# Conditional LoRA projection, four mixture-of-experts rounds and a gated feed-forward network

A Trainium2 kernel in raw Bass, and a series of changes to it. Each change is traced through the code, then its result is given.

The kernel holds 2048 tokens as four chunks of 512 columns on 128 partitions and splits most matmul operands into a float32r high part and a low remainder. A conditioning stage merges low-rank weights for each batch, four rounds of 16 expert steps update `cur`, and a gated feed-forward network behind a language projection fills `x0`, which is stored to `out_t`. The Tensor engine fills eight PSUM banks in the order of `round_steps` and `FFN_UNITS`; Scalar applies activations and makes high parts, Vector does gating, sums and low parts, Pool shares the subtractions, and Sync moves data. Each engine runs its own program, and counting semaphores such as `h_done`, `g_done`, `hi_done`, `lo_done`, `y_done` and `add_done` order every reuse of a bank or a buffer slot. The weight low parts enter the feed-forward matmuls only when `inexact` is not zero.

## The inputs

The reference program's inputs, by name, type and shape:

~~~text
x: float32 [8, 256, 128]
itok_B_0_7: int32 [8]
itok_B_0_3: int32 [8]
L0_cond_wi: float32 [512, 128]
L0_cond_wo: float32 [128, 512]
L0_cond_common_wi_a: float32 [16, 128]
L0_cond_common_wi_b: float32 [512, 16]
L0_cond_common_wo_a: float32 [16, 512]
L0_cond_common_wo_b: float32 [128, 16]
L0_cond_experts_wi_a: float32 [8, 16, 128]
L0_cond_experts_wi_b: float32 [8, 512, 16]
L0_cond_experts_wo_a: float32 [8, 16, 512]
L0_cond_experts_wo_b: float32 [8, 128, 16]
L0_ffn_Wg: float32 [4, 128, 4]
L0_ffn_bg: float32 [4, 4]
L0_ffn_W1: float32 [4, 128, 512]
L0_ffn_b1: float32 [4, 512]
L0_ffn_W2: float32 [4, 512, 128]
L0_ffn_b2: float32 [4, 128]
L1_cond_lora_A: float32 [4, 16, 128]
L1_cond_lora_B: float32 [4, 128, 16]
L1_cond_lang_embed: float32 [4, 128]
L1_ffn_w1_w: float32 [512, 128]
L1_ffn_w1_s: float32 [512]
L1_ffn_w2_w: float32 [512, 128]
L1_ffn_w2_s: float32 [512]
L1_ffn_h1_w: float32 [512, 512]
L1_ffn_h1_s: float32 [512]
L1_ffn_h2_w: float32 [512, 512]
L1_ffn_h2_s: float32 [512]
L1_ffn_w3_w: float32 [128, 512]
L1_ffn_w3_s: float32 [128]
~~~

## The kernel

This version passes the check below. Parts that the changes do not touch are left out, as marked.

~~~python
from contextlib import ExitStack
import concourse.bass as bass
from concourse import mybir
ACT = mybir.ActivationFunctionType
ALU = mybir.AluOpType
AX_X = mybir.AxisListType.X
F32 = mybir.dt.float32
F32R = mybir.dt.float32r
I32 = mybir.dt.int32
P = 128
BATCHES, SEQ, D = 8, 256, 128
TOKENS = BATCHES * SEQ
CHUNK = 512
CHUNKS = TOKENS // CHUNK
PER_CHUNK = CHUNK // SEQ
F = 512
FC = F // P
RANK = 16
LORA_EXPERTS, LANGS = 8, 4
COND_ALPHA = 2.0
EXPERTS, ROUNDS = 4, 4
STEPS = CHUNKS * EXPERTS
BLOCKS = CHUNK // P
EARLY = 6
AHEAD = 4
LORA_W = D + F + F + D
MOE_AT = {0: [0], 1: [1], 2: [2], 3: [3], 4: [4], 5: [5], 6: [6, 7]}
FFN_PIECES = 3 + 2 * FC
WARM = 11
RING = 6
MOE_PIECES = 2 * EXPERTS * F // F
V_B1, V_B2, V_S1, V_S2, V_H1, V_H2, V_S3, V_WG = 0, 16, 20, 24, 28, 32, 36, 37
V_N = V_WG + ROUNDS * EXPERTS
MERGES = 2 * BATCHES + 2
Y_COND = BATCHES
Y_MOE = Y_COND + ROUNDS * STEPS
ADD0 = 2
ADD_MOE = ADD0 + ROUNDS * STEPS
LO_MOE = 2 * ROUNDS * STEPS
Z_ALL = 2 * CHUNKS
GATE_OPS = 11
GATED, H1, H2, W3, PROJECT, MIXTURE = range(6)
FFN_UNITS = ([(GATED, 0, 0), (GATED, 0, 1), (MIXTURE, CHUNKS - 1, 0), (GATED, 0, 2), (GATED, 0, 3)]
             + [(GATED, c, f) for c in range(1, CHUNKS - 1) for f in range(FC)]
             + [(PROJECT, CHUNKS - 1, 0), (H1, 0, 0), (H1, 0, 1), (GATED, CHUNKS - 1, 0), (GATED, CHUNKS - 1, 1),
                (H1, 0, 2), (GATED, CHUNKS - 1, 2), (GATED, CHUNKS - 1, 3), (H1, 0, 3)]
             + [(H1, c, o) for c in range(1, CHUNKS) for o in range(FC)]
             + [(H2, 0, o) for o in range(FC)]
             + [u for c in range(1, CHUNKS) for u in [(H2, c, o) for o in range(FC)] + [(W3, c - 1, 0)]]
             + [(W3, CHUNKS - 1, 0)])
FFN_STAGES = ([(GATED, c) for c in range(CHUNKS - 1)] + [(PROJECT, CHUNKS - 1), (GATED, CHUNKS - 1)]
              + [(H1, c) for c in range(CHUNKS)] + [(H2, 0)]
              + [u for c in range(1, CHUNKS) for u in [(H2, c), (W3, c - 1)]] + [(W3, CHUNKS - 1)])
SLOTS = 5
def hidden_at(kind, c):
    return CHUNKS * kind + c
def wide_at(kind, c):
    return CHUNKS * (kind - H1) + c
def adaln_ffn(nc, x_t, batch_ids, cond_base, lora_all, lang_lora, lang_embed,
              moe_w, vecs, gate_bias, ffn_w, out_t):
    ctx = ExitStack()
    with ctx:
        def sb(name, shape, dt):
            return ctx.enter_context(nc.sbuf_tensor(name, shape, dt))
        def sem(name):
            return ctx.enter_context(nc.semaphore(name))
# ... lines 67 to 105 left out
        cw_row = sb("cw_row", [EXPERTS * BLOCKS, P], F32)
        cw_dram = nc.dram_tensor("cw_dram", [2, EXPERTS * CHUNK], F32).ap()
        base = cur[:, CHUNKS - 2:CHUNKS, :]
        lora = stage[:, 0:2 * LORA_W].rearrange("p (h n) -> p h n", h=2)
        lang_f = [at.rearrange("p h (b n) -> p (h b) n", n=2 * D) for at in (act_out[:, 0, :, :], prod[:])]
        merged = act_out[:, 1, :, :]
        mer_hi = ffn_hi[:, 0:2 * AHEAD, :].rearrange("p (b m) f -> p b m f", m=2)
        mer_lo = ffn_lo[:, 0:2 * AHEAD, :].rearrange("p (b m) f -> p b m f", m=2)
        moe_raw = cw_all[:].rearrange("p s e t -> p s (e t)")
        silu = stage[:, 0:FC * CHUNK].rearrange("p (f t) -> p f t", t=CHUNK)
        ffn_raw = stage[:].rearrange("p (i f) -> p i f", f=F)
        bank = ctx.enter_context(nc.psum_tensor("bank", [P, 8, CHUNK], F32))
        MERGE, GATE, LAST = 6, 7, 1
        x_in = [sem(f"x_in{c}") for c in range(CHUNKS)]
        ids_in, base_in, lang_in, small_in = (sem(n) for n in ("ids_in", "base_in", "lang_in", "small_in"))
        lora_in = [sem(f"lora_in{b}") for b in range(BATCHES)]
        moe_in = [sem(f"moe_in{i}") for i in range(4)]
        ffn_in = [sem(f"ffn_in{i}") for i in range(2)]
        const_done = sem("const_done")
        x0_hi, x0_split = sem("x0_hi"), sem("x0_split")
        merge_done = sem("merge_done")
        merge_free = sem("merge_free")
# ... lines 128 to 150 left out
        low_done = [sem(f"low_done{i}") for i in range(2)]
        out_done = sem("out_done")
        block = ctx.enter_context(nc.Block())
        def lora_rows(b):
            return slice(32 * (b % 4), 32 * (b % 4) + 2 * RANK)
        def merge_bank(m):
            return GATE if m < EARLY and m % 2 == 1 else MERGE
        def project_bank(c):
            return LAST if c == CHUNKS - 1 else GATE
        def out_bank(c):
            return FC - 1 + FC * (c % 2)
        def l1_hidden(parts, mixture, t):
            if t % SLOTS < 3:
                return parts[:, t % SLOTS, :, :]
            return mixture[:, t % SLOTS - 3, :].rearrange("p (i t) -> p i t", t=CHUNK)
        def batch_cols(b):
            return slice(SEQ * (b % PER_CHUNK), SEQ * (b % PER_CHUNK) + SEQ)
        @block.sync
        def _(sp):
            sp.dma_start(ids[:], batch_ids).then_inc(ids_in, 16)
            sp.dma_start(x0[:, 0, :], x_t[:, 0:CHUNK]).then_inc(x_in[0], 16)
            sp.dma_start(base, cond_base).then_inc(base_in, 16)
            sp.wait_ge(ids_in, 16)
            for b in range(BATCHES):
# ... lines 175 to 177 left out
                if b % 2 == 1 and b // 2 + 1 < CHUNKS:
                    c = b // 2 + 1
                    sp.dma_start(x0[:, c, :], x_t[:, c * CHUNK:(c + 1) * CHUNK]).then_inc(x_in[c], 16)
            sp.dma_start(vec[:], vecs).then_inc(small_in, 16)
            sp.dma_start(gbias[:], gate_bias.to_broadcast([P, ROUNDS * EXPERTS])).then_inc(small_in, 16)
            for b in range(BATCHES):
                e = sp.value_load(ids[0:1, BATCHES + b:BATCHES + b + 1], min_val=0, max_val=LANGS - 1)
# ... lines 185 to 188 left out
            def store_gate(slot, copied, read, stored):
                sp.wait_ge(cw_copied, copied)
                if read is not None:
                    sp.wait_ge(cw_ready[slot], read)
                sp.dma_start(cw_dram[slot:slot + 1, :].rearrange("s (r t) -> (s r) t", t=P), cw_row[:])\
                  .then_inc(cw_stored, 16)
                sp.wait_ge(cw_stored, stored)
            def broadcast_gate(slot):
                sp.dma_start(cw_all[:, slot, :, :].rearrange("p e t -> p (e t)"),
                             cw_dram[slot:slot + 1, :].to_broadcast([P, EXPERTS * CHUNK])).then_inc(cw_ready[slot], 16)
            for slot in range(2):
                store_gate(slot, slot + 1, None, 16 * slot + 16)
# ... lines 201 to 203 left out
            with sp.Fori(1, ROUNDS * CHUNKS // 2) as pair:
# ... lines 205 to 207 left out
                for slot, (copied, stored, gated) in enumerate(counts):
                    store_gate(slot, copied, read, stored)
                    sp.wait_ge(add_done, gated)
                    broadcast_gate(slot)
            for c in range(CHUNKS):
                sp.wait_ge(evac_done, Z_ALL + c + 1)
                sp.dma_start(out_t[:, c * CHUNK:(c + 1) * CHUNK], x0[:, c, :]).then_inc(out_done, 16)
            sp.wait_ge(out_done, 16 * CHUNKS)
        @block.gpsimd
        def _(pool):
            pool.memset(ident[:], 0.0).then_inc(const_done, 1)
            pool.memset(upper[:], 1.0).then_inc(const_done, 1)
            for i in range(EXPERTS):
                pool.memset(need[:, i:i + 1], 2.0 - i).then_inc(const_done, 1)
            pool.wait_ge(const_done, 2 + EXPERTS)
            pool.affine_select(out=ident[:], in_=ident[:], compare_op=ALU.not_equal, fill=1.0, base=0,
                               pattern=[[-1, P]], channel_multiplier=1).then_inc(const_done, 1)
            pool.affine_select(out=upper[:], in_=upper[:], compare_op=ALU.is_gt, fill=0.0, base=0,
                               pattern=[[-1, EXPERTS], [1, EXPERTS]], channel_multiplier=0).then_inc(const_done, 1)
            for b in range(-1, BATCHES):
                for m in range(2 * b + 5 if b >= 0 else 0, min(2 * b + 7, 2 * BATCHES)):
                    pool.wait_ge(mer_hi_done, m + 1)
                    pool.tensor_tensor(mer_lo[:, m // 2 % AHEAD, m % 2, :], merged[:, m % 2, :],
                                       mer_hi[:, m // 2 % AHEAD, m % 2, :].bitcast(F32), ALU.subtract)\
                        .then_inc(mer_lo_done, 1)
                for i in MOE_AT.get(b, ()):
                    piece = slice((i % EXPERTS) * F, (i % EXPERTS + 1) * F)
                    pool.wait_ge(moe_hi_done, i + 1)
                    pool.tensor_tensor(moe_lo[:, i // EXPERTS, piece], moe_raw[:, i // EXPERTS, piece],
                                       moe_hi[:, i // EXPERTS, piece].bitcast(F32), ALU.subtract)\
                        .then_inc(moe_lo_done, 1)
            def residual(c):
                pool.wait_ge(logit_done, CHUNKS * (ROUNDS - 1) + c + 1)
                pool.wait_ge(xs_done, CHUNKS * (ROUNDS - 1) + c + 1)
                pool.tensor_tensor(cur[:, c, :], cur[:, c, :], x0[:, c, :], ALU.add).then_inc(res_done, 1)
            pool.wait_ge(merge_done, MERGES)
            pool.dma_start(ffn_raw, ffn_w[:, 0:RING, :]).then_inc(ffn_in[0], 16)
            for c in range(CHUNKS - 1):
                residual(c)
            for i in range(FFN_PIECES):
                if i == 2:
                    residual(CHUNKS - 1)
                if i == FFN_PIECES - RING:
                    pool.wait_ge(ffn_lo_done, i)
                    pool.dma_start(ffn_raw[:, 0:i, :], ffn_w[:, RING:FFN_PIECES, :]).then_inc(ffn_in[1], 16)
                pool.wait_ge(ffn_hi_done, i + 1)
                pool.tensor_tensor(ffn_lo[:, i, :], ffn_raw[:, i % RING, :], ffn_hi[:, i, :].bitcast(F32),
                                   ALU.subtract).then_inc(ffn_lo_done, 1)
            pool.wait_ge(low_max_done, FFN_PIECES + 1)
            pool.partition_all_reduce(low_any[:], low_row[:], P, bass.bass_isa.ReduceOp.max).then_inc(low_any_done, 1)
            for c in range(CHUNKS):
                t = hidden_at(GATED, c)
                pool.wait_ge(hi_done, LO_MOE + 2 * t + 1)
                pool.tensor_tensor(l1_hidden(hid_lo, moe_lo, t)[:, 0:2, :], act_out[:, 0, :, :],
                                   l1_hidden(hid_hi, moe_hi, t)[:, 0:2, :].bitcast(F32), ALU.subtract)\
                    .then_inc(low_done[0], 1)
        @block.tensor
        def _(pe):
            def product(out, w_hi, w_lo, r_hi, r_lo, start, stop):
                pe.matmul(out, w_hi, r_hi, start=start, stop=False)
                mm = pe.matmul(out, w_hi, r_lo, start=False, stop=stop and w_lo is None)
                if w_lo is None:
                    return mm
                return pe.matmul(out, w_lo, r_hi, start=False, stop=stop)
# ... lines 272 to 319 left out
            def logits(c, rnd):
                for t in range(BLOCKS):
                    mm = pe.matmul(bank[:, GATE, t * EXPERTS:(t + 1) * EXPERTS], cur[:, c, t * P:(t + 1) * P],
                                   vec[:, bass.ds(V_WG + EXPERTS * rnd, EXPERTS)], start=True, stop=True)
                mm.then_inc(logit_done, 1)
            def turn_gate(q):
                pe.wait_ge(cw_done, q + 1)
                pe.transpose(bank[0:EXPERTS * BLOCKS, GATE, P:2 * P], cw_tok[:].rearrange("p e t -> p (e t)"),
                             ident[:]).then_inc(cw_turned, 1)
            def expert_in(n, s, rnd):
# ... lines 330 to 332 left out
                for f in range(FC):
# ... lines 334 to 336 left out
                    product(bank[:, f, :], moe_hi[:, 0, w], moe_lo[:, 0, w], xhi[:, c, :], xlo[:, c, :],
                            True, True).then_inc(h_done, 1)
            def expert_out(n, s):
                e = s % EXPERTS
                pe.wait_ge(add_done, n + 1)
                for fc in range(FC):
                    if fc % 2 == 0:
                        pe.wait_ge(lo_done, 2 * n + fc // 2 + 1)
                    w = slice(e * F + fc * D, e * F + (fc + 1) * D)
                    mm = product(bank[:, 4 + s % 2, :], moe_hi[:, 1, w], moe_lo[:, 1, w],
                                 hid_hi[:, s % 2, fc, :], hid_lo[:, s % 2, fc, :], fc == 0, fc == FC - 1)
                mm.then_inc(y_done, 1)
            def project(c):
                pe.wait_ge(xs_done, CHUNKS * ROUNDS + c + 1)
                if c == 0:
                    pe.wait_ge(cw_copied, CHUNKS * ROUNDS)
                    pe.wait_ge(merge_free, MERGES)
                elif c < CHUNKS - 1:
                    pe.wait_ge(evac_done, 2 * c)
                else:
                    pe.wait_ge(add_done, ADD_MOE + FC * (c - 1) + LAST // 2 + 1)
                for j in range(PER_CHUNK):
                    b, t = PER_CHUNK * c + j, slice(j * SEQ, (j + 1) * SEQ)
                    mm = product(bank[:, project_bank(c), t], lang_hi[:, b, :], lang_lo[:, b, :], xhi[:, c, t], xlo[:, c, t],
                                 True, True)
                mm.then_inc(proj_done, 1)
            def round_steps(rnd, last):
                for s in range(STEPS):
                    n = STEPS * rnd + s
                    if s < STEPS - 1:
                        expert_in(n + 1, s + 1, rnd)
                    elif not last:
                        expert_in(n + 1, 0, rnd + 1)
                    c = s // EXPERTS - 1
                    if s == 1:
                        pe.wait_ge(add_done, ADD0 + STEPS * rnd)
                        pe.wait_ge(cw_copied, CHUNKS * rnd + CHUNKS - 1)
                        logits(CHUNKS - 1, rnd)
                    elif s % EXPERTS == 1:
                        if last:
                            project(c)
                        else:
                            pe.wait_ge(add_done, ADD0 + n - 1)
                            pe.wait_ge(cw_copied, CHUNKS * (rnd + 1) + c)
                            logits(c, rnd + 1)
                    if last and s == STEPS - 1:
                        return
                    if last and s == STEPS - 2:
                        pe.wait_ge(low_any_done, 1)
                        pe.reg_load(inexact, low_any[0:1, 0:1].bitcast(I32))
                    expert_out(n, s)
                    if s == 3:
                        turn_gate(CHUNKS * rnd + CHUNKS - 1)
                    elif s % EXPERTS == 3 and not last:
                        turn_gate(CHUNKS * (rnd + 1) + c)
            inexact = pe.alloc_register("inexact")
            pe.wait_ge(const_done, 4 + EXPERTS)
# ... lines 394 to 416 left out
                    merge(2 * b + 7)
            pe.wait_ge(moe_lo_done, MOE_PIECES)
            pe.wait_ge(relu_lo, BATCHES)
            expert_in(0, 0, 0)
            turn_gate(CHUNKS - 2)
            with pe.Fori(0, ROUNDS - 1) as rnd:
                round_steps(rnd, False)
            round_steps(ROUNDS - 1, True)
            def gated(c, f, w_lo):
                at = 2 * f
                if c == 0:
                    if f == 0:
                        pe.wait_ge(evac_done, Z_ALL - 2)
                    if f < 2:
                        pe.wait_ge(g_done, FC * (ROUNDS * STEPS - 1) + 2 * f + 2)
                    elif f == 2:
                        pe.wait_ge(add_done, ADD_MOE)
                elif c < CHUNKS - 1:
                    pe.wait_ge(add_done, ADD_MOE + FC * (c - 1) + f + 1)
                else:
                    at = FC + 2 * (f % 2)
                    if f == 0:
                        pe.wait_ge(evac_done, Z_ALL)
                    pe.wait_ge(add_done, ADD_MOE + FC * c + f - 1)
                w = slice(f * P, (f + 1) * P)
                product(bank[:, at, :], ffn_hi[:, 0, w], w_lo and ffn_lo[:, 0, w], xhi[:, c, :], xlo[:, c, :], True, True)
                product(bank[:, at + 1, :], ffn_hi[:, 1, w], w_lo and ffn_lo[:, 1, w], xhi[:, c, :], xlo[:, c, :],
                        True, True).then_inc(gated_done, 1)
            def contract(out, piece, w, t, w_lo):
                for i in range(FC):
                    if i % 2 == 0:
                        pe.wait_ge(low_done[i // 2], t + 1)
                    at, cols = piece(i, w)
                    mm = product(out, ffn_hi[:, at, cols], w_lo and ffn_lo[:, at, cols],
                                 l1_hidden(hid_hi, moe_hi, t)[:, i, :], l1_hidden(hid_lo, moe_lo, t)[:, i, :],
                                 i == 0, i == FC - 1)
                return mm
            def wide(kind, c, o, w_lo):
                at = wide_at(kind, c)
                if at == 0:
                    pe.wait_ge(add_done, ADD_MOE + FC * (CHUNKS - 2) + o // 2 + 1)
                    if o == LAST:
                        pe.wait_ge(evac_done, Z_ALL)
                elif at == 1:
                    pe.wait_ge(add_done, ADD_MOE + FC * (CHUNKS - 1) + 2 + o // 2 + 1)
                else:
                    pe.wait_ge(gelu_done, FC * (at - 2) + o + 1)
                    if o == FC - 1 and kind == H2 and c >= 2:
                        pe.wait_ge(evac_done, Z_ALL + c - 1)
                first = 2 + FC * (kind - H1)
                contract(bank[:, o + FC * (at % 2), :], lambda i, w: (first + i, w), slice(o * P, (o + 1) * P),
                         hidden_at(kind - 1, c), w_lo).then_inc(o_done, 1)
            def narrow(c, w_lo):
                pe.wait_ge(gelu_done, FC * wide_at(H2, c) + FC)
                contract(bank[:, out_bank(c), :], lambda i, w: (FFN_PIECES - 1, slice(i * P, (i + 1) * P)), None,
                         hidden_at(H2, c), w_lo).then_inc(y_done, 1)
            def ffn(w_lo):
                for kind, c, i in FFN_UNITS:
                    if kind == PROJECT:
                        project(c)
                    elif kind == MIXTURE:
                        expert_out(ROUNDS * STEPS - 1, STEPS - 1)
                    elif kind == GATED:
                        gated(c, i, w_lo)
                    elif kind == W3:
                        narrow(c, w_lo)
                    else:
                        wide(kind, c, i, w_lo)
            with pe.If_eq(inexact, 0):
                ffn(None)
            with pe.Else():
                ffn(True)
        @block.scalar
        def _(act):
            def merged_high(m):
                if m >= 2 * BATCHES:
                    act.wait_ge(merge_done, m + 1)
                    half = m - 2 * BATCHES
                    act.activation(lang_hi[:, 4 * half:4 * half + 4, :].rearrange("p b d -> p (b d)"),
                                   bank[:, MERGE, :], ACT.Copy).then_inc(mer_hi_done, 1)
                    return
                b = m // 2
                act.wait_ge(merge_free, m + 1)
                if b >= AHEAD:
                    act.wait_ge(cond_h_done if m % 2 == 0 else y_done, b - AHEAD + 1)
                act.activation(mer_hi[:, b % AHEAD, m % 2, :], merged[:, m % 2, :], ACT.Copy).then_inc(mer_hi_done, 1)
            def tanh_gate(q):
                act.wait_ge(gate_step, GATE_OPS * q + GATE_OPS)
                act.activation(tanh_gap[:], half_gap[:], ACT.Tanh).then_inc(tanh_done, 1)
            def copy_gate(q, first):
                act.wait_ge(cw_turned, q + 1)
                if not first:
                    act.wait_ge(cw_stored, 16 * q)
                act.activation(cw_row[:], bank[0:EXPERTS * BLOCKS, GATE, P:2 * P], ACT.Copy, scale=0.5)\
                   .then_inc(cw_copied, 1)
            def hidden(n, s, first=False):
                e = s % EXPERTS
                for f in range(FC):
                    if f % 2 == 0 and not first:
                        act.wait_ge(lo_done, 2 * n + f // 2 - 1)
                    act.wait_ge(h_done, FC * n + f + 1)
                    act.activation(act_out[:, f // 2, f % 2, :], bank[:, f, :], ACT.Gelu_apprx_tanh,
                                   bias=vec[:, V_B1 + e * FC + f:V_B1 + e * FC + f + 1]).then_inc(g_done, 1)
                    if f % 2 == 1:
                        if f == 1:
                            act.wait_ge(y_done, Y_COND if first else n + Y_COND - 1)
                        act.wait_ge(g_done, FC * n + f + 1)
                        act.activation(hid_hi[:, s % 2, f - 1:f + 1, :], act_out[:, f // 2, :, :], ACT.Copy)\
                           .then_inc(hi_done, 1)
            def project_high(c):
                act.wait_ge(proj_done, c + 1)
                for j in range(PER_CHUNK):
                    b, t = PER_CHUNK * c + j, slice(j * SEQ, (j + 1) * SEQ)
                    act.activation(xhi[:, c, t], bank[:, project_bank(c), t], ACT.Identity, bias=emb[:, b:b + 1])\
                       .then_inc(z_hi, 1)
            def round_steps(rnd, last):
                for s in range(STEPS):
                    n = STEPS * rnd + s
                    if s <= EXPERTS:
                        if s % EXPERTS == 0:
                            copy_gate(CHUNKS * rnd + CHUNKS - 2 + s // EXPERTS, False)
                    elif s % EXPERTS == 0 and not last:
                        copy_gate(CHUNKS * (rnd + 1) + s // EXPERTS - 2, False)
                    if s < STEPS - 1:
                        hidden(n + 1, s + 1)
                    elif not last:
                        hidden(n + 1, 0)
                    c = s // EXPERTS - 1
                    if s == 2:
                        tanh_gate(CHUNKS * rnd + CHUNKS - 1)
                    elif s % EXPERTS == 1 and s > 1 and last:
                        project_high(c)
                    elif s % EXPERTS == 2 and not last:
                        tanh_gate(CHUNKS * (rnd + 1) + c)
                    if last and s < FFN_PIECES:
                        act.wait_ge(ffn_in[s // RING], 16)
                        act.activation(ffn_hi[:, s, :], ffn_raw[:, s % RING, :], ACT.Copy).then_inc(ffn_hi_done, 1)
            def relu_high(b):
                act.wait_ge(cond_h_done, b + 1)
                if b >= 2:
                    act.wait_ge(y_done, b - 1)
                act.activation(hid_hi[:, b % 2, 0:2, :], bank[:, 2 * (b % 2):2 * (b % 2) + 2, :], ACT.Relu)\
                   .then_inc(relu_hi, 1)
            def conditioned(c):
                act.wait_ge(y_done, PER_CHUNK * (c + 1))
                if c >= CHUNKS - 2:
                    act.wait_ge(merge_free, 2 * BATCHES)
                act.activation(cur[:, c, :], bank[:, 4 + c % 2, :], ACT.Copy).then_inc(cond_cur, 1)
                act.activation(xhi[:, c, :], bank[:, 4 + c % 2, :], ACT.Copy).then_inc(cond_xhi, 1)
            act.wait_ge(const_done, 2 + EXPERTS)
            act.activation(low_any[0:1, :], need[0:1, 0:1], ACT.Gelu_apprx_tanh)
# ... lines 568 to 573 left out
            for b in range(BATCHES):
# ... lines 575 to 579 left out
                if b % 2 == 0 and c + 2 < CHUNKS:
                    act.wait_ge(x_in[c + 2], 16)
                    act.activation(xhi[:, c + 2, :], x0[:, c + 2, :], ACT.Copy).then_inc(x0_hi, 1)
                if b + 1 < BATCHES:
                    relu_high(b + 1)
# ... lines 585 to 596 left out
            act.wait_ge(mer_lo_done, 2 * BATCHES)
            hidden(0, 0, True)
            with act.Fori(0, ROUNDS - 1) as rnd:
                round_steps(rnd, False)
            round_steps(ROUNDS - 1, True)
            def high(t, pr, done, count):
                if pr == 0 and t < 2:
                    act.wait_ge(y_done, Y_MOE - 1 + t)
                act.wait_ge(done, count)
                act.activation(l1_hidden(hid_hi, moe_hi, t)[:, 2 * pr:2 * pr + 2, :], act_out[:, pr, :, :], ACT.Copy)\
                   .then_inc(hi_done, 1)
            for kind, c in FFN_STAGES:
                if kind == PROJECT:
                    project_high(c)
                elif kind == GATED:
                    t = hidden_at(kind, c)
                    if c == 0:
                        act.wait_ge(ffn_lo_done, FFN_PIECES)
                    for f in range(FC):
                        act.wait_ge(gated_done, FC * c + f + 1)
                        if c >= 1:
                            act.wait_ge(add_done, ADD_MOE + FC * (c - 1) + f + 1)
                        at = 2 * f if c < CHUNKS - 1 else FC + 2 * (f % 2)
                        act.activation(silu[:, f, :], bank[:, at, :], ACT.Silu,
                                       scale=vec[:, V_S1 + f:V_S1 + f + 1]).then_inc(silu_done, 1)
                        if f == 1 and 1 <= c < CHUNKS - 1:
                            high(t - 1, 1, add_done, ADD_MOE + FC * c)
                        elif f == 2:
                            high(t, 0, add_done, ADD_MOE + FC * c + 2)
                    if c >= CHUNKS - 2:
                        high(t, 1, add_done, ADD_MOE + FC * c + FC)
                elif kind < W3:
                    t, at, v = hidden_at(kind, c), wide_at(kind, c), V_H1 if kind == H1 else V_H2
                    for o in range(FC):
                        act.wait_ge(o_done, FC * at + o + 1)
                        if o % 2 == 0:
                            act.wait_ge(low_done[o // 2], t)
                        act.activation(act_out[:, o // 2, o % 2, :], bank[:, o + FC * (at % 2), :], ACT.Gelu,
                                       scale=vec[:, v + o:v + o + 1]).then_inc(gelu_done, 1)
                        if o % 2 == 1:
                            high(t, o // 2, gelu_done, FC * at + o + 1)
        @block.vector
        def _(dve):
            def x0_low(c):
                dve.wait_ge(x0_hi, c + 1)
                dve.tensor_tensor(xlo[:, c, :], x0[:, c, :], xhi[:, c, :].bitcast(F32), ALU.subtract)\
                   .then_inc(x0_split, 1)
            def merged_sum(m):
                if m >= 2 * BATCHES:
                    half = m - 2 * BATCHES
                    dve.wait_ge(mer_hi_done, m + 1)
                    pick = slice(4 * half, 4 * half + 4)
                    dve.tensor_tensor(lang_lo[:, pick, :].rearrange("p b d -> p (b d)"), bank[:, MERGE, :],
                                      lang_hi[:, pick, :].rearrange("p b d -> p (b d)").bitcast(F32),
                                      ALU.subtract).then_inc(merge_free, 1)
                    return
                b = m // 2
                if m == 0:
                    dve.wait_ge(base_in, 16)
                dve.wait_ge(merge_done, m + 1)
                if m >= 2:
                    dve.wait_ge(mer_lo_done, m - 1)
                dve.scalar_tensor_tensor(merged[:, m % 2, :], bank[:, merge_bank(m), :], COND_ALPHA, base[:, m % 2, :],
                                         ALU.mult, ALU.add).then_inc(merge_free, 1)
            def gate_scores(c, rnd):
# ... lines 662 to 665 left out
                dve.tensor_tensor(logit[:], bank[:, GATE, 0:BLOCKS * EXPERTS].rearrange("p (t e) -> p t e", e=EXPERTS),
                                  gbias[:, bass.ds(EXPERTS * rnd, EXPERTS)].unsqueeze(1)
                                  .to_broadcast([P, BLOCKS, EXPERTS]), ALU.add).then_inc(gate_step, 1)
                dve.wait_ge(gate_step, at + 1)
                dve.tensor_tensor(beats[:], logit[:].unsqueeze(3).to_broadcast(shape),
                                  logit[:].unsqueeze(2).to_broadcast(shape), ALU.is_ge).then_inc(gate_step, 1)
                dve.tensor_reduce(top[:], logit[:], AX_X, ALU.max).then_inc(gate_step, 1)
                dve.wait_ge(gate_step, at + 2)
                dve.tensor_tensor(beats_up[:].rearrange("p t i j -> p t (i j)"),
                                  beats[:].rearrange("p t i j -> p t (i j)"),
# ... lines 676 to 695 left out
            def gate_weights(q):
                dve.wait_ge(tanh_done, q + 1)
                dve.scalar_tensor_tensor(cw_tok[:].rearrange("p e t -> p t e"), tanh_gap[:], 1.0, chosen[:],
                                         ALU.add, ALU.mult).then_inc(cw_done, 1)
            def hidden_low(n, s):
                for pr in range(2):
                    dve.wait_ge(hi_done, 2 * n + pr + 1)
                    dve.tensor_tensor(hid_lo[:, s % 2, 2 * pr:2 * pr + 2, :], act_out[:, pr, :, :],
                                      hid_hi[:, s % 2, 2 * pr:2 * pr + 2, :].bitcast(F32), ALU.subtract)\
                       .then_inc(lo_done, 1)
            def round_steps(rnd, last):
                for s in range(STEPS):
                    n, c, e = STEPS * rnd + s, s // EXPERTS, s % EXPERTS
                    if s == 3:
                        gate_weights(CHUNKS * rnd + CHUNKS - 1)
                    elif s % EXPERTS == 3 and not last:
                        gate_weights(CHUNKS * (rnd + 1) + c - 1)
                    if s < STEPS - 1:
                        hidden_low(n + 1, s + 1)
                    elif not last:
                        hidden_low(n + 1, 0)
                    if last and e == 1 and c >= 1:
                        project_low(c - 1)
                    if e == 0:
                        dve.wait_ge(cw_ready[c % 2], 16 * (2 * rnd + c // 2 + 1))
                    dve.wait_ge(y_done, Y_COND + n + 1)
                    dve.wait_ge(add_done, n + 1)
                    dve.scalar_tensor_tensor(prod[:, s % 2, :], bank[:, 4 + s % 2, :], vec[:, V_B2 + e:V_B2 + e + 1],
                                             cw_all[:, c % 2, e, :], ALU.add, ALU.mult).then_inc(prod_done, 1)
                    dve.wait_ge(prod_done, n + 1)
                    dve.wait_ge(add_done, ADD0 + n)
                    if last and e == 0:
                        dve.wait_ge(res_done, c + 1)
                    dve.tensor_tensor(cur[:, c, :], cur[:, c, :], prod[:, s % 2, :], ALU.add).then_inc(add_done, 1)
                    if s == 1:
                        gate_scores(CHUNKS - 1, rnd)
                    elif s % EXPERTS == 1 and not last:
                        gate_scores(c - 1, rnd + 1)
                    if last and 1 <= s <= FFN_PIECES:
                        dve.wait_ge(ffn_lo_done, s)
                        dve.tensor_reduce(low_max[:, s - 1:s], ffn_lo[:, s - 1, :].bitcast(F32), AX_X, ALU.max,
                                          apply_absolute_value=True).then_inc(low_max_done, 1)
                    elif last and s == FFN_PIECES + 1:
                        dve.wait_ge(low_max_done, FFN_PIECES)
                        dve.tensor_reduce(low_row[:], low_max[:], AX_X, ALU.max).then_inc(low_max_done, 1)
                    if e == EXPERTS - 1:
                        split_cur(rnd, c)
            def split_cur(rnd, c):
                dve.wait_ge(add_done, ADD0 + STEPS * rnd + EXPERTS * c + EXPERTS)
                dve.tensor_copy(xhi[:, c, :], cur[:, c, :]).then_inc(xhi_done, 1)
                dve.wait_ge(xhi_done, CHUNKS * rnd + c + 1)
                dve.tensor_tensor(xlo[:, c, :], cur[:, c, :], xhi[:, c, :].bitcast(F32), ALU.subtract)\
                   .then_inc(xs_done, 1)
            def project_low(c):
                dve.wait_ge(z_hi, PER_CHUNK * c + PER_CHUNK)
                for j in range(PER_CHUNK):
                    b, t = PER_CHUNK * c + j, slice(j * SEQ, (j + 1) * SEQ)
                    dve.scalar_tensor_tensor(xlo[:, c, t], bank[:, project_bank(c), t], emb[:, b:b + 1],
                                             xhi[:, c, t].bitcast(F32), ALU.add, ALU.subtract).then_inc(evac_done, 1)
            def conditioned_low(c):
                dve.wait_ge(cond_cur, c + 1)
                dve.wait_ge(cond_xhi, c + 1)
                dve.tensor_tensor(xlo[:, c, :], bank[:, 4 + c % 2, :], xhi[:, c, :].bitcast(F32), ALU.subtract)\
                   .then_inc(xs_done, 1)
            def relu_low(b):
                dve.wait_ge(relu_hi, b + 1)
                dve.scalar_tensor_tensor(hid_lo[:, b % 2, 0:2, :], bank[:, 2 * (b % 2):2 * (b % 2) + 2, :], 0.0,
                                         hid_hi[:, b % 2, 0:2, :].bitcast(F32), ALU.max, ALU.subtract)\
                   .then_inc(relu_lo, 1)
            dve.wait_ge(x_in[0], 16)
            dve.tensor_copy(xhi[:, 0, :], x0[:, 0, :]).then_inc(x0_hi, 1)
            x0_low(0)
            for m in range(EARLY):
                merged_sum(m)
            relu_low(0)
            for b in range(BATCHES):
                c = b // 2 - 1
                if EARLY <= 2 * b + 5 < MERGES:
                    merged_sum(2 * b + 5)
                if b % 2 == 1 and c >= 0:
                    if c == 0:
                        dve.wait_ge(small_in, 32)
                        dve.wait_ge(const_done, 4 + EXPERTS)
                    gate_scores(c, 0)
                if 2 * b + 6 < MERGES:
                    merged_sum(2 * b + 6)
                if b + 1 < BATCHES:
# ... lines 783 to 789 left out
                        x0_low(c + 2)
            conditioned_low(CHUNKS - 1)
            dve.wait_ge(xs_done, CHUNKS)
            for i in range(2):
                dve.memset(prod[:, i, :], 0.0).then_inc(add_done, 1)
            hidden_low(0, 0)
            with dve.Fori(0, ROUNDS - 1) as rnd:
                round_steps(rnd, False)
            round_steps(ROUNDS - 1, True)
            def stage_low(t, pr):
                dve.wait_ge(hi_done, LO_MOE + 2 * t + pr + 1)
                dve.tensor_tensor(l1_hidden(hid_lo, moe_lo, t)[:, 2 * pr:2 * pr + 2, :], act_out[:, pr, :, :],
                                  l1_hidden(hid_hi, moe_hi, t)[:, 2 * pr:2 * pr + 2, :].bitcast(F32), ALU.subtract)\
                   .then_inc(low_done[pr], 1)
            for kind, c in FFN_STAGES:
                if kind == PROJECT:
                    project_low(c)
                elif kind == W3:
                    dve.wait_ge(y_done, Y_MOE + c + 1)
                    dve.scalar_tensor_tensor(x0[:, c, :], bank[:, out_bank(c), :], vec[:, V_S3:V_S3 + 1], cur[:, c, :],
                                             ALU.mult, ALU.add).then_inc(evac_done, 1)
                else:
                    t = hidden_at(kind, c)
                    if kind == GATED:
                        for f in range(FC):
                            if f == 2 and 1 <= c < CHUNKS - 1:
                                stage_low(t - 1, 1)
                            dve.wait_ge(silu_done, FC * c + f + 1)
                            if c == 0:
                                dve.wait_ge(lo_done, LO_MOE)
                            elif f % 2 == 0:
                                dve.wait_ge(low_done[f // 2], t)
                            at = 2 * f if c < CHUNKS - 1 else FC + 2 * (f % 2)
                            dve.scalar_tensor_tensor(act_out[:, f // 2, f % 2, :], bank[:, at + 1, :],
                                                     vec[:, V_S2 + f:V_S2 + f + 1], silu[:, f, :],
                                                     ALU.mult, ALU.mult).then_inc(add_done, 1)
                        if c >= CHUNKS - 2:
                            stage_low(t, 1)
                    else:
                        for pr in range(2):
                            stage_low(t, pr)
def kernel(**inputs):
    import numpy as np
    import concourse.bacc as bacc
    from concourse.bass_utils import run_bass_kernel_spmd
    a = {k: np.asarray(v) for k, v in inputs.items()}
    def down(w):
        return w.T.reshape(-1, P, w.shape[0]).transpose(1, 0, 2)
    def cols(v):
        return v.reshape(-1, P).T
    def factors(ia, ib, oa, ob):
        return np.concatenate([ia, np.swapaxes(ib, -1, -2), oa, np.swapaxes(ob, -1, -2)], axis=-1)
    c, f, g = "L0_cond_", "L0_ffn_", "L1_ffn_"
    common, expert = (factors(*(a[f"{c}{kind}_{w}"] for w in ("wi_a", "wi_b", "wo_a", "wo_b")))
                      for kind in ("common", "experts"))
    arrays = {
        "x_t": a["x"].reshape(TOKENS, D).T,
        "batch_ids": np.concatenate([a["itok_B_0_7"], a["itok_B_0_3"]]).reshape(1, 2 * BATCHES),
        "cond_base": np.stack([a[c + "wi"].T, down(a[c + "wo"]).reshape(P, F)], axis=1),
        "lora_all": np.concatenate([np.broadcast_to(common, expert.shape), expert], axis=1),
        "lang_lora": np.concatenate([a["L1_cond_lora_A"], np.swapaxes(a["L1_cond_lora_B"], 1, 2)], axis=2),
        "lang_embed": a["L1_cond_lang_embed"],
        "moe_w": np.stack([a[f + "W1"].transpose(1, 0, 2).reshape(P, EXPERTS * F),
                           a[f + "W2"].reshape(EXPERTS * FC, P, D).transpose(1, 0, 2).reshape(P, EXPERTS * F)], axis=1),
        "vecs": np.concatenate([cols(a[f + "b1"]), cols(a[f + "b2"]), cols(a[g + "w1_s"]), cols(a[g + "w2_s"]),
                                cols(a[g + "h1_s"]), cols(a[g + "h2_s"]), cols(a[g + "w3_s"]),
                                a[f + "Wg"].transpose(1, 0, 2).reshape(P, ROUNDS * EXPERTS)], axis=1),
        "gate_bias": a[f + "bg"].reshape(1, ROUNDS * EXPERTS),
        "ffn_w": np.concatenate([a[g + "w1_w"].T[:, None, :], a[g + "w2_w"].T[:, None, :], down(a[g + "h1_w"]),
                                 down(a[g + "h2_w"]), down(a[g + "w3_w"]).reshape(P, 1, F)], axis=1),
    }
    arrays = {k: np.ascontiguousarray(v) for k, v in arrays.items()}
    nc = bacc.Bacc("TRN2", target_bir_lowering=False, num_devices=1)
    args = [nc.dram_tensor(k, v.shape, mybir.dt.from_np(v.dtype), kind="ExternalInput").ap()
            for k, v in arrays.items()]
    out = nc.dram_tensor("out_t", (P, TOKENS), F32, kind="ExternalOutput").ap()
    adaln_ffn(nc, *args, out)
    r = run_bass_kernel_spmd(nc, [arrays], core_ids=[0])
    return np.ascontiguousarray(r.results[0]["out_t"].T).reshape(BATCHES, SEQ, D)
~~~

## The check

Each version is built for the chip and then run in the instruction-level simulator with its race detector on. The run must end, and the outputs must be finite and agree with the reference within bounds. A version can fail by a data race (a PSUM bank conflict among them), a semaphore race, a deadlock, NaN or inf, wrong values, a read of memory that it has not written, or a refusal by the build. The simulator fills memory that was never written with NaN and refuses most reads of bytes that still belong to an earlier tile.

## Change 1, to the kernel above

~~~diff
--- before.py
+++ after.py
@@ -770,7 +770,7 @@
             relu_low(0)
             for b in range(BATCHES):
                 c = b // 2 - 1
-                if EARLY <= 2 * b + 5 < MERGES:
+                if 2 * b + 5 < MERGES:
                     merged_sum(2 * b + 5)
                 if b % 2 == 1 and c >= 0:
                     if c == 0:
~~~

The change drops the `EARLY <=` lower bound, so the Vector loop calls `merged_sum(2 * b + 5)` from `b` equal to 0 onward. Two things are to be checked: whether each `merged_sum(m)` is issued exactly once, so that every count on `merge_free` names the intended merge, and whether `merged[:, m % 2, :]` is written only after the earlier merge's readers have finished.

`for m in range(EARLY)` with `EARLY` equal to 6 already issues `merged_sum(0)` to `merged_sum(5)`. At `b` equal to 0 the expression `2 * b + 5` is 5, below `MERGES`, which is 18. Merge 5 is therefore issued a second time, after `relu_low(0)` and before `merged_sum(6)`. Its extra increment becomes the seventh of `merge_free`, the count that `merged_high(6)` takes as merge 6.

Both calls write `merged[:, 1, :]`, a view of `act_out`, and both wait for `merge_done` at 6 and `mer_lo_done` at 4. Four counts of `mer_lo_done` say that Pool has finished with merge 3. They say nothing of the first merge 5 write, of the Scalar copy that `merge_free` at 6 admits, or of Pool's subtraction, which posts the sixth count. The Trainium skill's page "VectorE: DVE Perf Modes" says that the drain between Vector operations is no data-visibility fence. The second write races on `act_out`, and this comes before any reader acts on the wrong `merge_free` count.

Verdict: it fails with a data race.

Result: the version failed with a data race.

~~~text
RaceCondition: Single-core race (core 0)
WRITE(act_out) without proper synchronization with prior op WRITE(act_out) which is DVE instruction #8, but this WRITE is only synchronized with DVE instructions through #7.
Prior Instruction I-4552 : DVE TensorScalarPtr wait:S[mer_lo_done]>=4 out=[dt.float32@act_out_set+1536:[[2048, 128], [1, 512]]] in=[dt.float32@bank_set+3584:[[4096, 128], [1, 512]], 2, dt.float32@cur_set+1536:[[2048, 128], [1, 512]]] op0=AluOpType.mult reverse0=False op1=AluOpType.add reverse1=False apply_transpose=False is_tensor_scalar_addr=False is_scalar_tensor_tensor=True is_tensor_tensor_scan=False negate_second_output=False  update:S[merge_free]++1
[cut]
~~~

## Change 2, to the kernel above

~~~diff
--- before.py
+++ after.py
@@ -40,9 +40,9 @@
 Z_ALL = 2 * CHUNKS
 GATE_OPS = 11
 GATED, H1, H2, W3, PROJECT, MIXTURE = range(6)
-FFN_UNITS = ([(GATED, 0, 0), (GATED, 0, 1), (MIXTURE, CHUNKS - 1, 0), (GATED, 0, 2), (GATED, 0, 3)]
+FFN_UNITS = ([(GATED, 0, 0), (GATED, 0, 1), (GATED, 0, 2), (MIXTURE, CHUNKS - 1, 0), (GATED, 0, 3)]
              + [(GATED, c, f) for c in range(1, CHUNKS - 1) for f in range(FC)]
-             + [(PROJECT, CHUNKS - 1, 0), (H1, 0, 0), (H1, 0, 1), (GATED, CHUNKS - 1, 0), (GATED, CHUNKS - 1, 1),
+             + [(H1, 0, 0), (PROJECT, CHUNKS - 1, 0), (H1, 0, 1), (GATED, CHUNKS - 1, 0), (GATED, CHUNKS - 1, 1),
                 (H1, 0, 2), (GATED, CHUNKS - 1, 2), (GATED, CHUNKS - 1, 3), (H1, 0, 3)]
              + [(H1, c, o) for c in range(1, CHUNKS) for o in range(FC)]
              + [(H2, 0, o) for o in range(FC)]
@@ -115,7 +115,7 @@
         silu = stage[:, 0:FC * CHUNK].rearrange("p (f t) -> p f t", t=CHUNK)
         ffn_raw = stage[:].rearrange("p (i f) -> p i f", f=F)
         bank = ctx.enter_context(nc.psum_tensor("bank", [P, 8, CHUNK], F32))
-        MERGE, GATE, LAST = 6, 7, 1
+        MERGE, GATE, LAST = 6, 7, 3
         x_in = [sem(f"x_in{c}") for c in range(CHUNKS)]
         ids_in, base_in, lang_in, small_in = (sem(n) for n in ("ids_in", "base_in", "lang_in", "small_in"))
         lora_in = [sem(f"lora_in{b}") for b in range(BATCHES)]
@@ -157,8 +157,12 @@
             return GATE if m < EARLY and m % 2 == 1 else MERGE
         def project_bank(c):
             return LAST if c == CHUNKS - 1 else GATE
+        def gated_bank(c, f):
+            return (0, 2, 6, 4)[f] if c < CHUNKS - 1 else FC + 2 * (f % 2)
         def out_bank(c):
             return FC - 1 + FC * (c % 2)
+        def unsplit(t):
+            return cw_all[:, t % 2, :, :] if t < CHUNKS else act_out[:].rearrange("p a b t -> p (a b) t")
         def l1_hidden(parts, mixture, t):
             if t % SLOTS < 3:
                 return parts[:, t % SLOTS, :, :]
@@ -258,7 +262,7 @@
             for c in range(CHUNKS):
                 t = hidden_at(GATED, c)
                 pool.wait_ge(hi_done, LO_MOE + 2 * t + 1)
-                pool.tensor_tensor(l1_hidden(hid_lo, moe_lo, t)[:, 0:2, :], act_out[:, 0, :, :],
+                pool.tensor_tensor(l1_hidden(hid_lo, moe_lo, t)[:, 0:2, :], unsplit(t)[:, 0:2, :],
                                    l1_hidden(hid_hi, moe_hi, t)[:, 0:2, :].bitcast(F32), ALU.subtract)\
                     .then_inc(low_done[0], 1)
         @block.tensor
@@ -423,21 +427,20 @@
                 round_steps(rnd, False)
             round_steps(ROUNDS - 1, True)
             def gated(c, f, w_lo):
-                at = 2 * f
+                at = gated_bank(c, f)
                 if c == 0:
                     if f == 0:
                         pe.wait_ge(evac_done, Z_ALL - 2)
                     if f < 2:
                         pe.wait_ge(g_done, FC * (ROUNDS * STEPS - 1) + 2 * f + 2)
-                    elif f == 2:
-                        pe.wait_ge(add_done, ADD_MOE)
+                    elif f == 3:
+                        pe.wait_ge(prod_done, ROUNDS * STEPS)
                 elif c < CHUNKS - 1:
                     pe.wait_ge(add_done, ADD_MOE + FC * (c - 1) + f + 1)
                 else:
-                    at = FC + 2 * (f % 2)
                     if f == 0:
                         pe.wait_ge(evac_done, Z_ALL)
-                    pe.wait_ge(add_done, ADD_MOE + FC * c + f - 1)
+                    pe.wait_ge(add_done, ADD_MOE + (FC * c if f == 0 else FC * c - 1 if f == 1 else FC * c + f - 1))
                 w = slice(f * P, (f + 1) * P)
                 product(bank[:, at, :], ffn_hi[:, 0, w], w_lo and ffn_lo[:, 0, w], xhi[:, c, :], xlo[:, c, :], True, True)
                 product(bank[:, at + 1, :], ffn_hi[:, 1, w], w_lo and ffn_lo[:, 1, w], xhi[:, c, :], xlo[:, c, :],
@@ -603,7 +606,8 @@
                 if pr == 0 and t < 2:
                     act.wait_ge(y_done, Y_MOE - 1 + t)
                 act.wait_ge(done, count)
-                act.activation(l1_hidden(hid_hi, moe_hi, t)[:, 2 * pr:2 * pr + 2, :], act_out[:, pr, :, :], ACT.Copy)\
+                act.activation(l1_hidden(hid_hi, moe_hi, t)[:, 2 * pr:2 * pr + 2, :], unsplit(t)[:, 2 * pr:2 * pr + 2, :],
+                               ACT.Copy)\
                    .then_inc(hi_done, 1)
             for kind, c in FFN_STAGES:
                 if kind == PROJECT:
@@ -616,8 +620,7 @@
                         act.wait_ge(gated_done, FC * c + f + 1)
                         if c >= 1:
                             act.wait_ge(add_done, ADD_MOE + FC * (c - 1) + f + 1)
-                        at = 2 * f if c < CHUNKS - 1 else FC + 2 * (f % 2)
-                        act.activation(silu[:, f, :], bank[:, at, :], ACT.Silu,
+                        act.activation(silu[:, f, :], bank[:, gated_bank(c, f), :], ACT.Silu,
                                        scale=vec[:, V_S1 + f:V_S1 + f + 1]).then_inc(silu_done, 1)
                         if f == 1 and 1 <= c < CHUNKS - 1:
                             high(t - 1, 1, add_done, ADD_MOE + FC * c)
@@ -798,7 +801,7 @@
             round_steps(ROUNDS - 1, True)
             def stage_low(t, pr):
                 dve.wait_ge(hi_done, LO_MOE + 2 * t + pr + 1)
-                dve.tensor_tensor(l1_hidden(hid_lo, moe_lo, t)[:, 2 * pr:2 * pr + 2, :], act_out[:, pr, :, :],
+                dve.tensor_tensor(l1_hidden(hid_lo, moe_lo, t)[:, 2 * pr:2 * pr + 2, :], unsplit(t)[:, 2 * pr:2 * pr + 2, :],
                                   l1_hidden(hid_hi, moe_hi, t)[:, 2 * pr:2 * pr + 2, :].bitcast(F32), ALU.subtract)\
                    .then_inc(low_done[pr], 1)
             for kind, c in FFN_STAGES:
@@ -815,12 +818,9 @@
                             if f == 2 and 1 <= c < CHUNKS - 1:
                                 stage_low(t - 1, 1)
                             dve.wait_ge(silu_done, FC * c + f + 1)
-                            if c == 0:
-                                dve.wait_ge(lo_done, LO_MOE)
-                            elif f % 2 == 0:
-                                dve.wait_ge(low_done[f // 2], t)
-                            at = 2 * f if c < CHUNKS - 1 else FC + 2 * (f % 2)
-                            dve.scalar_tensor_tensor(act_out[:, f // 2, f % 2, :], bank[:, at + 1, :],
+                            if c >= 2 and f % 2 == 0:
+                                dve.wait_ge(low_done[f // 2], t - 1)
+                            dve.scalar_tensor_tensor(unsplit(t)[:, f, :], bank[:, gated_bank(c, f) + 1, :],
                                                      vec[:, V_S2 + f:V_S2 + f + 1], silu[:, f, :],
                                                      ALU.mult, ALU.mult).then_inc(add_done, 1)
                         if c >= CHUNKS - 2:
~~~

The change keeps the gated products of the FFN in `cw_all` through `unsplit`, remaps their banks with `gated_bank`, sets `LAST` to 3 and reorders `FFN_UNITS`. Two things are to be checked: whether every reader of a `cw_all` slot has finished before `unsplit(t)` is written there, and whether the waits in `gated`, `wide` and `project` cover the last reader of each remapped bank.

The mixture product reads `cw_all[:, c % 2, e, :]` and is followed by `dve.wait_ge(prod_done, n + 1)`, so all 64 products are complete before the stages start. `unsplit(0)` and `unsplit(1)` take slots 0 and 1. Chunks 2 and 3 reuse them after `low_done[f // 2]` reaches 1 and 2. The subtraction posting each count is that pair's last reader, and it waited on `hi_done` for Scalar's copy.

Units 0 to 3 of chunks 0 to 2 write banks 0/1, 2/3, 6/7 and 4/5. In chunk 0, `g_done` at 254 and 256 ends the Gelu reads, `evac_done` at 6 frees bank 7, `merge_free` at 18 in `project(0)` freed bank 6, and `prod_done` at 64 frees banks 4 and 5. Chunks 1 and 2 wait for the same unit of the chunk before. Chunk 3 waits for `add_done` at 78, 77, 79 and 80, the last readers of banks 4/5, 6/7, 4/5 and 6/7. `project(3)` waits for 76, unit (2, 1), which read bank 3. For H1, `wide` waits for 75 or 76 in chunk 0, and on bank 3 also for `evac_done` at 8; in chunk 1, on banks 4 to 7, it waits for 81 or 82, units (3, 2) and (3, 3).

Verdict: it passes the check.

Result: the version passed the check.

## Change 3, on top of change 2

~~~diff
--- before.py
+++ after.py
@@ -262,7 +262,7 @@
             for c in range(CHUNKS):
                 t = hidden_at(GATED, c)
                 pool.wait_ge(hi_done, LO_MOE + 2 * t + 1)
-                pool.tensor_tensor(l1_hidden(hid_lo, moe_lo, t)[:, 0:2, :], unsplit(t)[:, 0:2, :],
+                pool.tensor_tensor(l1_hidden(hid_lo, moe_lo, t)[:, 0:2, :], act_out[:, 0, :, :],
                                    l1_hidden(hid_hi, moe_hi, t)[:, 0:2, :].bitcast(F32), ALU.subtract)\
                     .then_inc(low_done[0], 1)
         @block.tensor
@@ -384,8 +384,6 @@
                             pe.wait_ge(cw_copied, CHUNKS * (rnd + 1) + c)
                             logits(c, rnd + 1)
                     if last and s == STEPS - 1:
-                        return
-                    if last and s == STEPS - 2:
                         pe.wait_ge(low_any_done, 1)
                         pe.reg_load(inexact, low_any[0:1, 0:1].bitcast(I32))
                     expert_out(n, s)
~~~

The change makes the Pool subtraction read `act_out[:, 0, :, :]` and lets `round_steps` on the Tensor engine run its last step to the end. Two things are to be checked: whether Pool subtracts `hid_hi` or `moe_hi` from the same values that `high` copied, and whether `expert_out` runs once for the last mixture step, so that `y_done` keeps its counts.

`high` copies `hid_hi` or `moe_hi` from `unsplit(t)`, which for `t` below 4 is a slot of `cw_all`, and the gating product writes there. Pool now subtracts from `act_out[:, 0, :, :]`, which still holds Gelu values of the last expert step. Its low part is wrong, but `contract` reads that part only in the H1 units.

`round_steps(ROUNDS - 1, True)` no longer returns at step 15, so it issues `expert_out(63, 15)` into bank 5 and raises `y_done` to 72. That is the `Y_COND + n + 1` which admits the Vector product of step 63 to bank 5. `FFN_UNITS` still holds `(MIXTURE, CHUNKS - 1, 0)`, which issues `expert_out(63, 15)` again. Its waits, `add_done` at 64 and `lo_done` at 127 and 128, were met by the first call. The three gated units in between wait only on `evac_done` and `g_done`.

The second set of matmuls therefore writes bank 5 with nothing ordering it against the Vector read. This precedes every H1 unit, so the collision is met before the wrong low part.

Verdict: it fails with a data race.

Result: the version failed with a data race.

~~~text
PsumBankConflict: PSUM bank conflict (core 0): DVE READ(bank) and the earlier PE WRITE(bank) both use PSUM bank 5, partitions 0-31, and nothing orders them: the earlier instruction is PE instruction #1904 and engine DVE is only synchronized with PE instructions through #1885. Two engines may not access one 2048-byte PSUM bank within the same 32-partition quadrant at the same time, reads included and whether or not their bytes overlap (here partitions 0-127 on PE and 0-127 on DVE): the bank is one single-ported RAM per partition and the hardware does not arbitrate. On trn2 the NEFF runs to completion and NRT reports TRAINIUM_NC_ERROR_TYPE_PSUM_COLLISION (NRT_EXEC_COMPLETED_WITH_ERR, code 1004), a colliding read can return corrupted data and a colliding Activation or DVE write is mostly dropped; measured for every pairing of a PE write, an Activation read or write and a DVE read or write in one block, clean across quadrants and across banks. Order the two with a semaphore wait, or put them on different banks. (neuron-cc's scheduler fences such pairs, in a pass concourse does not run; Tile serializes the accesses to each PSUM bank.)
[cut]
~~~
